# Two attention stages, layer norms and a capacity-limited top-1 MoE layer

A Trainium2 kernel in raw Bass, and a series of changes to it. Each change is traced through the code, then its result is given.

The kernel walks 64 tiles of 128 tokens, each in two halves of 8 heads and 12 groups `k`. Within a half, Pool adds `negm` and the causal mask to a score group in `prob`, ScalarE takes `Exp`, VectorE multiplies by v, and TensorE sums the groups into `acc_d` and `acc_n` through identity matmuls. Stages of the preceding tile (projections, layer norms, the second attention, gating and experts) run in the same periods through the PSUM bank `post` (the experts also through `pre`) and store three rows per token to `scratch`. A last loop over 16 blocks of 4 tiles applies `keep` and the final norms. Order between and within engines comes from counted semaphore waits written by hand.

## The inputs

The reference program's inputs, by name, type and shape:

~~~text
L0_attn_x: float32 [8, 1024, 256]
L0_attn_Wq: float32 [256, 1024]
L0_attn_bq: float32 [1024]
L0_attn_Wk: float32 [256, 1024]
L0_attn_bk: float32 [1024]
L0_attn_Wv: float32 [256, 1024]
L0_attn_bv: float32 [1024]
L0_attn_Wo: float32 [1024, 256]
L0_attn_bo: float32 [256]
L0_ffn_in_proj_w: float32 [768, 256]
L0_ffn_in_proj_b: float32 [768]
L0_ffn_out_proj_w: float32 [256, 256]
L0_ffn_out_proj_b: float32 [256]
L0_ffn_ln1_g: float32 [256]
L0_ffn_ln1_b: float32 [256]
L0_ffn_ln2_g: float32 [256]
L0_ffn_ln2_b: float32 [256]
L0_ffn_wg: float32 [256, 8]
L0_ffn_w1: float32 [8, 256, 1024]
L0_ffn_b1: float32 [8, 1024]
L0_ffn_w2: float32 [8, 1024, 256]
L0_ffn_b2: float32 [8, 256]
~~~

## The kernel

This version passes the check below. Parts that the changes do not touch are left out, as marked.

~~~python
from contextlib import ExitStack
import concourse.bass as bass
from concourse import mybir
F32 = mybir.dt.float32
BF16 = mybir.dt.bfloat16
ALU = mybir.AluOpType
ACT = mybir.ActivationFunctionType
AX = mybir.AxisListType
P = 128
B, S, D = 8, 1024, 256
NB = P // B
T = S // NB
CH = D // P
H, C = 16, 64
HID = H * C
HH = H // 2
HC = HH * C
MH = 4
E, FF = 8, 1024
FC = FF // P
CAP = B * S // E
EPS = 1e-5
NEG = -1e30
SPLIT = 52
ROWS = C - SPLIT
GROUPS = [(j, 4) for j in range(0, 44, 4)] + [(44, 8)]
NG = len(GROUPS)
SLOTS, VSLOTS = 4, 3
RB = 4
NRB = ROWS // RB
assert NG % SLOTS == 0 and NG % VSLOTS == 0 and ROWS == NG and GROUPS[-1][0] + GROUPS[-1][1] == SPLIT
FT = 4
def size(g):
    j0, nj = GROUPS[g]
    return nj * HH * (SPLIT - j0)
def build(nc, x, Wq, bq, Wk, bk, Wv, bv, Wo, bo, in_w, in_b, out_w, out_b, g1, be1, g2, be2, wg, w1, b1, w2, b2, out):
    with ExitStack() as ctx:
        def sb(name, shape, dt=F32):
            return ctx.enter_context(nc.sbuf_tensor("sb_" + name, shape, dt))
        def ps(name):
            return ctx.enter_context(nc.psum_tensor("ps_" + name, [P, 512], F32))
        def sems(names):
            return [ctx.enter_context(nc.semaphore(n)) for n in names.split()]
# ... lines 44 to 49 left out
        BO = 3 * HID
        BV, BOUT, BE = BO + D, BO + 2 * D, BO + 3 * D
        NBIAS = BE + E * D
        bias3 = sb("bias3", [3, NBIAS], BF16)
        bias_qk = sb("bias_qk", [P, 4])
        b1T = sb("b1T", [P, FC, E])
        b1c = sb("b1c", [P, FC, 3])
        ones3 = sb("ones3", [3, P], BF16)
        ident = sb("ident", [P, P])
        same_n = sb("same_n", [P, P])
        earlier = sb("earlier", [P, P], BF16)
        entry = sb("entry", [P, P], BF16)
        before = sb("before", [P, P], BF16)
        gains = sb("gains", [P, 4, D])
        scan_max = sb("scan_max", [P, HC])
        scan_min = sb("scan_min", [P, HC])
        first_of = sb("first_of", [P, E])
        NJ = max(nj for _, nj in GROUPS)
        causal = sb("causal", [P, NJ, NJ])
        minus_half = sb("minus_half", [P, FT])
        minus_later = sb("minus_later", [3, 2])
        x_in = sb("x_in", [P, D])
        xT = sb("xT", [P, CH, P])
        x_res = sb("x_res", [P, D])
        k8 = [sb(f"k8_{i}", [P, HC]) for i in range(2)]
        negm = [sb(f"negm_{i}", [P, HC]) for i in range(2)]
        qrow = [sb(f"qrow_{i}", [P, HH, ROWS]) for i in range(2)]
        kmax = sb("kmax", [P, HC])
        kmin = sb("kmin", [P, HC])
        arena = sb("arena", [P, sum(size(i) for i in range(SLOTS)) + sum(size(i) for i in range(VSLOTS))])
        prow = sb("prow", [P, ROWS, HH, C])
        drow = [sb(f"drow_{i}", [P, HH, ROWS]) for i in range(2)]
        nrow = sb("nrow", [P, HH, ROWS])
        rden = sb("rden", [P, HH, C])
        attn = sb("attn", [P, HH, C])
        attnT = sb("attnT", [P, HID // P, P])
        r1 = sb("r1", [P, D])
        x2 = sb("x2", [P, D])
        x2T = sb("x2T", [P, CH, P])
        qkT = sb("qkT", [P, 4, P])
        v2 = sb("v2", [P, D])
        sc = sb("sc", [P, MH, P])
        nmx = sb("nmx", [P, MH])
        den2 = sb("den2", [P, MH])
        rden2 = sb("rden2", [P, MH])
        pT = sb("pT", [P, MH, P])
        o2 = sb("o2", [P, D])
        o2T = sb("o2T", [P, CH, P])
# ... lines 98 to 136 left out
        scratch = nc.dram_tensor("scratch", [T, P, 3, D], F32, kind="Internal").ap()
        (consts_ready, loaded_w, loaded_bias, loaded_raw, loaded_gain, loaded_e0, loaded_e1, raw_ps, raw_sb,
         w1T_ps, w1T_sb, b1c_ready, we_ps, we_sb, bias_ready, rows_zero, pool_seq, dve_seq) = sems(
            "consts_ready loaded_w loaded_bias loaded_raw loaded_gain loaded_e0 loaded_e1 raw_ps raw_sb "
            "w1T_ps w1T_sb b1c_ready we_ps we_sb bias_ready rows_zero pool_seq dve_seq")
        (x_loaded, xT_ps, xT_sb, k_ps, k_sb, q_ready, v_ready, kscan, mprod, m_ready, qrow_ready,
         b_done, a_added, a_done, p_done, e_done, d_done, f_done, row_done, rowe_done, rowf_done,
         recip_done, finish_done) = sems(
            "x_loaded xT_ps xT_sb k_ps k_sb q_ready v_ready kscan mprod m_ready qrow_ready "
            "b_done a_added a_done p_done e_done d_done f_done row_done rowe_done rowf_done "
            "recip_done finish_done")
        (at_ps, at_sb, wo_ps, res_loaded, r_done, ln_stats, ln_mean, var_ready, rstd_ready, x2_done, x2_stored,
         x2T_ps, x2T_sb, qk_ps, qk_sb, v2_ps, v2_sb, sc_even, sc_ps, sc_masked, max_done, exp2_done, pT_ps, pT_sb,
         pv2_ps, rden2_done, o2_done, o2T_ps, o2T_sb, out_ps, y1_norm, y1_gain, y1_done, y1_stored, y1T_ps, y1T_sb,
         gate_ps, logit_done, lmax_done, shifted_done, lsum_done, first_done, fmax_done, chosen_done, gate_done,
         moe_ps, z_added, z_stored) = sems(
            "at_ps at_sb wo_ps res_loaded r_done ln_stats ln_mean var_ready rstd_ready x2_done x2_stored "
            "x2T_ps x2T_sb qk_ps qk_sb v2_ps v2_sb sc_even sc_ps sc_masked max_done exp2_done pT_ps pT_sb "
            "pv2_ps rden2_done o2_done o2T_ps o2T_sb out_ps y1_norm y1_gain y1_done y1_stored y1T_ps y1T_sb "
            "gate_ps logit_done lmax_done shifted_done lsum_done first_done fmax_done chosen_done gate_done "
            "moe_ps z_added z_stored")
        (rank_ps, rank_seq, keep_done, tiles_loaded0, tiles_loaded1, fin_seq, fin_var, fin_rstd, fin_out,
         out_stored0, out_stored1) = sems(
            "rank_ps rank_seq keep_done tiles_loaded0 tiles_loaded1 fin_seq fin_var fin_rstd fin_out "
            "out_stored0 out_stored1")
        loaded_e = [loaded_e0, loaded_e1]
        tiles_loaded = [tiles_loaded0, tiles_loaded1]
        out_stored = [out_stored0, out_stored1]
        xt = x.rearrange("l (t n) d -> t l n d", n=NB)
        outt = out.rearrange("l (t n) d -> t l n d", n=NB)
        def tile_of(ap, i):
            if isinstance(i, int):
                return ap[i]
            sub = ap[bass.ds(i, 1)]
            return sub.rearrange("a p c d -> (a p) c d")
        def by_head(ap, w=C):
            return ap.rearrange("p (h c) -> p h c", c=w)
        def group(buf, g):
            j0, nj = GROUPS[g]
            return buf[:, 0:size(g)].rearrange("p (j h i) -> p j h i", j=nj, h=HH)
        def row(ap):
            return ap.rearrange("(a n) -> a n", a=1)
        PLAN = [
# ... lines 180 to 184 left out
        def stages(half, k, old, post_tile, next_half):
            for name in PLAN[half].get(k, []):
                if next_half if name.startswith("pre") else old if name in ("fin", "at") else post_tile:
                    yield name
        def all_periods(eng, period):
            period(0, 0, new=True, old=False, post_tile=False, next_half=True)
            period(0, 1, new=True, old=True, post_tile=False, next_half=True)
            with eng.Fori(1, T - 1) as t:
                period(t, 0, new=True, old=True, post_tile=True, next_half=True)
                period(t, 1, new=True, old=True, post_tile=True, next_half=True)
            period(T - 1, 0, new=True, old=True, post_tile=True, next_half=True)
            period(T - 1, 1, new=True, old=True, post_tile=True, next_half=False)
            period(T, 0, new=False, old=True, post_tile=True, next_half=False)
            period(T, 1, new=False, old=False, post_tile=True, next_half=False)
        def behind(t, half, k, lag):
            if k >= lag:
                return t, half, k - lag
            return (t, 0, k - lag + NG) if half else (t - 1, 1, k - lag + NG)
        def halves(t, half):
            return t * 2 + half
        def nth(t, half, g):
            return t * (2 * NG) + (half * NG + g + 1)
        def wait(eng, sem, value):
            if not isinstance(value, int) or value > 0:
                eng.wait_ge(sem, value)
        block = ctx.enter_context(nc.Block())
        @block.sync
        def _(sp):
# ... lines 213 to 225 left out
            for i, src in enumerate((g1, be1, g2, be2)):
                sp.dma_start(gains[:, i, :], row(src).broadcast_to([P, D])).then_inc(loaded_gain, 16)
            sp.wait_ge(raw_sb, 6)
            for e in range(2):
# ... lines 230 to 237 left out
            def period(t, half, new, old, post_tile, next_half):
                if half == 0 and new and next_half and not (isinstance(t, int) and t == T - 1):
                    sp.wait_ge(xT_ps, t + 1)
                    sp.dma_start(x_in[:], tile_of(xt, t + 1)).then_inc(x_loaded, 16)
                if not post_tile:
                    return
                if half == 0:
                    wait(sp, r_done, t * 2 - 2)
                    sp.dma_start(x_res[:], tile_of(xt, t - 1)).then_inc(res_loaded, 16)
                    sp.wait_ge(x2_done, t)
                    sp.dma_start(tile_of(scratch, t - 1)[:, 0, :], x2[:]).then_inc(x2_stored, 16)
                else:
                    sp.wait_ge(y1_done, t)
                    sp.dma_start(tile_of(scratch, t - 1)[:, 1, :], y1[:]).then_inc(y1_stored, 16)
                    sp.wait_ge(z_added, t * 8)
                    sp.dma_start(tile_of(scratch, t - 1)[:, 2, :], z[:]).then_inc(z_stored, 16)
# ... lines 254 to 258 left out
            def load(i, b):
                sp.dma_start(last[i].rearrange("p f c d -> p f (c d)"),
                             scratch[bass.ds(b * FT, FT)].rearrange("t p c d -> p t (c d)")).then_inc(tiles_loaded[i], 16)
            def store(i, b):
                sp.wait_ge(fin_out, b + 1)
                for f in range(FT):
                    sp.dma_start(tile_of(outt, b * FT + f), last[i][:, f, 0, :]).then_inc(out_stored[i], 16)
# ... lines 266 to 274 left out
            for i in range(2):
                sp.wait_ge(out_stored[i], 16 * FT * (T // FT // 2))
        @block.gpsimd
        def _(pool):
            done = [0]
            def link(ins):
                ins.then_inc(pool_seq, 1)
                done[0] += 1
                pool.wait_ge(pool_seq, done[0])
            link(nc.gpsimd.memset(ident[:], 1.0))
            link(nc.gpsimd.affine_select(out=ident[:], in_=ident[:], compare_op=ALU.is_equal, fill=0.0, base=0,
                                         pattern=[[-1, P]], channel_multiplier=1))
            link(nc.gpsimd.memset(same_n[:], NEG))
            for l in range(-(B - 1), B):
                link(nc.gpsimd.affine_select(out=same_n[:], in_=same_n[:], compare_op=ALU.not_equal, fill=0.0,
                                             base=l * NB, pattern=[[-1, P]], channel_multiplier=1))
            blocks = [m[:].rearrange("p (l n) -> p l n", n=NB) for m in (entry, before)]
            link(nc.gpsimd.memset(entry[:], 1.0))
            link(nc.gpsimd.affine_select(out=blocks[0], in_=blocks[0], compare_op=ALU.is_ge, fill=0.0, base=0,
                                         pattern=[[-NB, B], [0, NB]], channel_multiplier=1))
            link(nc.gpsimd.affine_select(out=blocks[0], in_=blocks[0], compare_op=ALU.is_ge, fill=0.0, base=NB - 1,
                                         pattern=[[NB, B], [0, NB]], channel_multiplier=-1))
            link(nc.gpsimd.affine_select(out=earlier[:], in_=entry[:], compare_op=ALU.is_ge, fill=0.0, base=-1,
                                         pattern=[[1, P]], channel_multiplier=-1))
            link(nc.gpsimd.memset(before[:], 1.0))
            link(nc.gpsimd.affine_select(out=blocks[1], in_=blocks[1], compare_op=ALU.is_ge, fill=0.0, base=-1,
                                         pattern=[[NB, B], [0, NB]], channel_multiplier=-1))
            link(nc.gpsimd.memset(minus_later[:], -1.0))
            for part in range(2):
                link(nc.gpsimd.affine_select(out=minus_later[:, part:part + 1], in_=minus_later[:, part:part + 1],
                                             compare_op=ALU.is_ge, fill=0.0, base=-1 - part, pattern=[[0, 1]],
                                             channel_multiplier=1))
            link(nc.gpsimd.memset(minus_half[:], -0.5))
            link(nc.gpsimd.memset(causal[:], 0.0))
            link(nc.gpsimd.affine_select(out=causal[:], in_=causal[:], compare_op=ALU.is_ge, fill=NEG, base=0,
                                         pattern=[[-1, NJ], [1, NJ]], channel_multiplier=0))
            nc.gpsimd.memset(ones3[:], 1.0).then_inc(consts_ready, 1)
            pool.wait_ge(bias_ready, 2)
            nc.gpsimd.memset(prow[:], 0.0).then_inc(rows_zero, 1)
            def period(t, half, new, old, post_tile, next_half):
                for k in range(NG):
                    if new:
                        n, (j0, nj) = nth(t, half, k), GROUPS[k]
                        p = group(prob[k % SLOTS], k)
                        if k == 0:
                            pool.wait_ge(m_ready, halves(t, half) + 1)
                        pool.wait_ge(b_done, n)
                        nc.gpsimd.tensor_tensor(
                            p, p, by_head(negm[half][:])[:, :, j0:SPLIT].unsqueeze(1).broadcast_to([P, nj, HH, SPLIT - j0]),
                            ALU.add).then_inc(a_added, 1)
                        pool.wait_ge(a_added, n)
                        corner = p[:, :, :, 0:nj]
                        nc.gpsimd.tensor_tensor(corner, corner, causal[:, 0:nj, 0:nj].unsqueeze(2).broadcast_to([P, nj, HH, nj]),
                                                ALU.add).then_inc(a_done, 1)
                    for name in stages(half, k, old, post_tile, next_half):
                        if name in ("r", "r2"):
                            pool.wait_ge(var_ready, t * 2 - (1 if name == "r" else 0))
                            nc.gpsimd.tensor_tensor(rstd[:], var[:], minus_half[:, 0:1], ALU.pow).then_inc(rstd_ready, 1)
            all_periods(pool, period)
            with pool.Fori(0, T // FT) as b:
                for i in range(2):
                    pool.wait_ge(fin_var, b * 2 + (i + 1))
                    nc.gpsimd.tensor_tensor(rstd4[:], var4[:], minus_half[:], ALU.pow).then_inc(fin_rstd, 1)
        @block.tensor
        def _(pe):
            mm = nc.tensor.matmul
            banks = q_ps + v_ps + [acc_d, acc_n]
            pe.wait_ge(consts_ready, 1)
            pe.wait_ge(loaded_raw, 64)
            for i in range(4):
                src, r0 = (in_w_raw, 2 * i) if i < 3 else (out_w_raw, 0)
                for r in range(2):
                    for c in range(CH):
# ... lines 348 to 376 left out
            def bias(bank, at, n):
                mm(bank[:, 0:n], ones3[:], bias3[:, at:at + n], start=True, stop=False)
            def project(bank, half, which):
                bias(bank, which * HID + half * HC, HC)
                for c in range(CH):
                    ins = mm(bank[:], xT[:, c, :], wqkv[:, c, which, half * HC:(half + 1) * HC], start=False, stop=(c == CH - 1))
                return ins
# ... lines 384 to 408 left out
            def sums(t, half, g):
                (j0, nj), n = GROUPS[g], nth(t, half, g)
                if g == 0:
                    wait(pe, finish_done, halves(t, half))
                for acc, buf, ready, done in ((acc_d, prob[g % SLOTS], p_done, d_done), (acc_n, pv[g % VSLOTS], e_done, f_done)):
                    pe.wait_ge(ready, n)
                    for j in range(nj):
                        ins = mm(by_head(acc[:])[:, :, j0:SPLIT], ident[:], group(buf, g)[:, j], start=(g == 0 and j == 0),
                                 stop=(g == NG - 1 and j == nj - 1), skip_group_check=True)
                    ins.then_inc(done, 1)
            def transposes(bank, src, n, done):
                for c in range(n):
                    ins = nc.tensor.transpose(bank[:, c * P:(c + 1) * P], src(c), ident[:])
                ins.then_inc(done, 1)
            def work(name, t, half):
                if name == "at":
                    pe.wait_ge(finish_done, halves(t, half))
                    if half == 0:
                        wait(pe, z_added, t * 8 - 8)
                    else:
                        wait(pe, o2T_sb, t)
                    transposes(post, lambda c: attn[:].rearrange("p h c -> p (h c)")[:, c * P:(c + 1) * P], 4, at_ps)
                if name == "wo":
                    pe.wait_ge(at_sb, t * 2)
                    bias(post, BO, D)
                    for c in range(HID // P):
                        ins = mm(post[:, 0:D], attnT[:, c, :], wo[:, c, :], start=False, stop=(c == HID // P - 1))
                    ins.then_inc(wo_ps, 1)
                if name == "x2":
                    pe.wait_ge(x2_done, t)
                    transposes(post, lambda c: x2[:, c * P:(c + 1) * P], CH, x2T_ps)
                if name == "qk":
                    pe.wait_ge(x2T_sb, t)
                    for m in range(4):
                        for c in range(CH):
                            ins = mm(post[:, m * P:(m + 1) * P], winT[:, c, m * P:(m + 1) * P], x2T[:, c, :],
                                     start=(c == 0), stop=(c == CH - 1))
                    ins.then_inc(qk_ps, 1)
                if name == "v2":
                    pe.wait_ge(qk_sb, t)
                    bias(post, BV, D)
                    for c in range(CH):
                        ins = mm(post[:, 0:D], x2T[:, c, :], winT[:, c, 2 * D:3 * D], start=False, stop=(c == CH - 1))
                    ins.then_inc(v2_ps, 1)
                if name == "sc":
                    pe.wait_ge(v2_sb, t)
                    for a in (0, 64):
                        if a:
                            pe.wait_ge(sc_even, t)
                        for m in range(2):
                            h = 2 * m + a // 64
                            ins = mm(post[:, h * P:(h + 1) * P], qkT[a:a + 64, m, :], qkT[a:a + 64, 2 + m, :],
                                     start=True, stop=True)
                        ins.then_inc(sc_ps if a else sc_even, 1)
                if name == "pT":
                    pe.wait_ge(exp2_done, t)
                    transposes(post, lambda h: sc[:, h, :], MH, pT_ps)
                if name == "pv2":
                    pe.wait_ge(pT_sb, t)
                    for h in range(MH):
                        ins = mm(post[:, h * 64:(h + 1) * 64], pT[:, h, :], v2[:, h * 64:(h + 1) * 64], start=True, stop=True)
                    ins.then_inc(pv2_ps, 1)
                if name == "o2T":
                    pe.wait_ge(o2_done, t)
                    transposes(post, lambda c: o2[:, c * P:(c + 1) * P], CH, o2T_ps)
                if name == "out":
                    pe.wait_ge(o2T_sb, t)
                    wait(pe, at_sb, t * 2 + 1 if not (isinstance(t, int) and t == T) else 2 * T)
                    bias(post, BOUT, D)
                    for c in range(CH):
                        ins = mm(post[:, 0:D], o2T[:, c, :], woutT[:, c, :], start=False, stop=(c == CH - 1))
                    ins.then_inc(out_ps, 1)
                if name == "y1T":
                    pe.wait_ge(y1_done, t)
                    transposes(post, lambda c: y1[:, c * P:(c + 1) * P], CH, y1T_ps)
                if name == "gate":
                    pe.wait_ge(y1T_sb, t)
                    for c in range(CH):
                        ins = mm(post[:, 0:E], y1T[:, c, :], wgate[:, c, :], start=(c == 0), stop=(c == CH - 1))
                    ins.then_inc(gate_ps, 1)
                if name in ("moe0", "moe1"):
                    m = int(name[3])
                    for i, bank in enumerate((post, pre)):
# ... lines 492 to 496 left out
                        else:
                            wait(pe, k_sb, halves(t, half) + 1 if not (isinstance(t, int) and t >= T - 1) else 2 * T)
                        bias(bank, BE + c4 * 512, 512)
                        for c in range(CH):
# ... lines 501 to 507 left out
            def period(t, half, new, old, post_tile, next_half):
                for k in range(NG):
                    if new if k >= 3 else old:
                        sums(*behind(t, half, k, 3))
                    for name in stages(half, k, old, post_tile, next_half):
                        prepare(name, t, half)
                        work(name, t, half)
# ... lines 515 to 518 left out
            for m, bank in zip((earlier, entry, before), (q_ps[0], q_ps[1], v_ps[0])):
                mm(bank[:], m[:], chosen[:].rearrange("p t e -> p (t e)"), start=True, stop=True).then_inc(rank_ps, 1)
        @block.scalar
        def _(act):
# ... lines 523 to 535 left out
            with act.Fori(0, E // 2) as pair:
                e0 = pair * 2
                for i in range(2):
                    for b in range(4):
                        act.wait_ge(w1T_ps, e0 * 4 + (4 * i + b + 1))
                        nc.scalar.copy(w1T[:, 2 * b:2 * b + 2, :].rearrange("p f (c n) -> p f c n", n=P),
                                       banks[b][:].rearrange("p (f c n) -> p f c n", f=2, c=CH)).then_inc(w1T_sb, 1)
                    nc.scalar.copy(b1c[:], b1T[:, :, bass.ds(e0 + i, 1)].broadcast_to([P, FC, 3])).then_inc(b1c_ready, 1)
                    act.wait_ge(we_ps, e0 + (i + 1))
                    for c in range(CH):
                        nc.scalar.copy(we[:, c, bass.ds((e0 + i) * D, D)], [acc_d, acc_n][c][:, 0:D])
                    nc.scalar.copy(bias_raw[:, bass.ds((e0 + i) * D + BE, D)], post[0:3, 0:D]).then_inc(we_sb, 1)
            def copy_out(ps_sem, n, dst, src, done):
                act.wait_ge(ps_sem, n)
                nc.scalar.copy(dst, src).then_inc(done, 1)
# ... lines 551 to 560 left out
            def work(name, t):
                if name == "exp2":
                    act.wait_ge(max_done, t)
                    for h in range(MH):
                        ins = go(sc[:, h, :], sc[:, h, :], ACT.Exp, bias=nmx[:, h:h + 1], accum_out=den2[:, h:h + 1])
                    ins.then_inc(exp2_done, 1)
                if name == "x2":
                    copy_out(x2T_ps, t, x2T[:].rearrange("p c n -> p (c n)"), post[:, 0:D], x2T_sb)
                if name == "v2":
                    copy_out(v2_ps, t, v2[:], post[:, 0:D], v2_sb)
                if name == "pT":
                    copy_out(pT_ps, t, pT[:].rearrange("p h n -> p (h n)"), post[:], pT_sb)
                if name == "o2T":
                    copy_out(o2T_ps, t, o2T[:].rearrange("p c n -> p (c n)"), post[:, 0:D], o2T_sb)
                if name == "y1T":
                    copy_out(y1T_ps, t, y1T[:].rearrange("p c n -> p (c n)"), post[:, 0:D], y1T_sb)
                if name == "gate":
                    act.wait_ge(shifted_done, t)
                    go(expd[:], shifted[:], ACT.Exp, accum_out=lsum[:]).then_inc(lsum_done, 1)
# ... lines 580 to 582 left out
            def period(t, half, new, old, post_tile, next_half):
                for k in range(NG):
                    if new if k >= 1 else old:
                        te, he, g = behind(t, half, k, 1)
                        act.wait_ge(a_done, nth(te, he, g))
                        p = prob[g % SLOTS]
                        go(p, p, ACT.Exp).then_inc(p_done, 1) if size(g) == p.shape[1] else \
                            go(p[:, 0:size(g)], p[:, 0:size(g)], ACT.Exp).then_inc(p_done, 1)
                    if new:
                        n, i = halves(t, half), SPLIT + k
                        if k == 0:
                            act.wait_ge(k_sb, n + 1)
                            act.wait_ge(qrow_ready, n + 1)
                            act.wait_ge(m_ready, n + 1)
                            wait(act, finish_done, n - 1)
                        if k % RB == 0:
                            wait(act, rowf_done, n * NRB - NRB + (k // RB + 1))
                        for h in range(HH):
                            ins = go(prow[:, k, h, 0:i + 1], k8[half][:, h * C:h * C + i + 1], ACT.Exp,
                                     bias=negm[half][:, h * C + i:h * C + i + 1], scale=qrow[half][:, h, k:k + 1],
                                     accum_out=drow[half][:, h, k:k + 1])
                        ins.then_inc(row_done, 1)
                    for name in stages(half, k, old, post_tile, next_half):
                        if name == "at":
                            c0 = 4 * (1 - half)
                            if half == 1:
                                wait(act, wo_ps, t)
                            copy_out(at_ps, halves(t, half), attnT[:, c0:c0 + 4, :].rearrange("p c n -> p (c n)"), post[:], at_sb)
                        prepare(name, t, half)
                        work(name, t)
            all_periods(act, period)
        @block.vector
        def _(dve):
            tt, stt, ts = nc.vector.tensor_tensor, nc.vector.scalar_tensor_tensor, nc.vector.tensor_scalar
            done = [0]
            def link(ins):
                ins.then_inc(dve_seq, 1)
                done[0] += 1
                dve.wait_ge(dve_seq, done[0])
# ... lines 622 to 628 left out
            def split(a, b):
                link(nc.vector.tensor_copy(bias3[:, a:b], bias_raw[:, a:b]))
                for part in range(2):
                    link(stt(out=bias_raw[:, a:b], in0=bias3[:, a:b], scalar=minus_later[:, part:part + 1], in1=bias_raw[:, a:b],
                             op0=ALU.mult, op1=ALU.add))
                    ins = nc.vector.tensor_copy(bias3[:, a:b], bias_raw[:, a:b])
                    if part == 0:
                        link(ins)
                return ins
# ... lines 638 to 651 left out
            def prepare(name, t, half):
                tn, hn = (t, 1) if half == 0 else (t + 1, 0)
                n = halves(tn, hn)
                if name == "pre_k":
                    dve.wait_ge(k_sb, n + 1)
                    nc.vector.tensor_tensor_scan(kmax[:], scan_max[:], k8[hn][:], 0.0, ALU.add, ALU.max).then_inc(kscan, 1)
                    nc.vector.tensor_tensor_scan(kmin[:], scan_min[:], k8[hn][:], 0.0, ALU.add, ALU.min).then_inc(kscan, 1)
                if name == "pre_q":
                    dve.wait_ge(q_ready, n + 1)
# ... lines 661 to 665 left out
                if name == "pre_m":
                    dve.wait_ge(mprod, n * 2 + 2)
                    wait(dve, a_added, nth(t, half, 0) - 1)
                    tt(negm[hn][:], kmax[:], kmin[:], ALU.min).then_inc(m_ready, 1)
            def product(t, half, g):
                (j0, nj), n = GROUPS[g], nth(t, half, g)
# ... lines 672 to 681 left out
            def times_v(t, half, g):
                (j0, nj), n = GROUPS[g], nth(t, half, g)
                w = SPLIT - j0
                if g == 0:
                    dve.wait_ge(v_ready, halves(t, half) + 1)
                dve.wait_ge(p_done, n)
                wait(dve, f_done, n - VSLOTS)
                tt(group(pv[g % VSLOTS], g), group(prob[g % SLOTS], g),
                   by_head(v_ps[half][:])[:, :, j0:j0 + nj].rearrange("p h j -> p j h").unsqueeze(3).broadcast_to([P, nj, HH, w]),
                   ALU.mult).then_inc(e_done, 1)
            def rows_times_v(t, half, b):
                dve.wait_ge(v_ready, halves(t, half) + 1)
                dve.wait_ge(row_done, halves(t, half) * ROWS + (b + 1) * RB)
                p = prow[:, b * RB:(b + 1) * RB]
                tt(p, p, by_head(v_ps[half][:]).unsqueeze(1).broadcast_to([P, RB, HH, C]), ALU.mult).then_inc(rowe_done, 1)
            def rows_sum(t, half, b):
                dve.wait_ge(rowe_done, halves(t, half) * NRB + (b + 1))
                nc.vector.tensor_reduce(nrow[:, :, b * RB:(b + 1) * RB].rearrange("p h r -> p r h"),
                                        prow[:, b * RB:(b + 1) * RB], AX.X, ALU.add).then_inc(rowf_done, 1)
            def finish(t, half):
                n = halves(t, half)
                other = 1 - half
                dve.wait_ge(d_done, n * NG)
                dve.wait_ge(f_done, n * NG)
                dve.wait_ge(rowf_done, n * NRB)
                wait(dve, at_ps, n - 1)
                nc.vector.reciprocal(rden[:, :, 0:SPLIT], by_head(acc_d[:])[:, :, 0:SPLIT])
                nc.vector.reciprocal(rden[:, :, SPLIT:C], drow[other][:]).then_inc(recip_done, 1)
                dve.wait_ge(recip_done, n)
                tt(attn[:, :, 0:SPLIT], by_head(acc_n[:])[:, :, 0:SPLIT], rden[:, :, 0:SPLIT], ALU.mult)
                tt(attn[:, :, SPLIT:C], nrow[:], rden[:, :, SPLIT:C], ALU.mult).then_inc(finish_done, 1)
            def layer_stats(n):
                dve.wait_ge(r_done, n)
                nc.vector.bn_stats(st[:], r1[:]).then_inc(ln_stats, 1)
                dve.wait_ge(ln_stats, n)
                nc.vector.memset(var[:], EPS)
                nc.vector.bn_aggr(mv[:], st[:]).then_inc(ln_mean, 1)
                dve.wait_ge(ln_mean, n)
                tt(var[:], mv[:, 1:2], var[:], ALU.add).then_inc(var_ready, 1)
            def work(name, t):
                if name == "r":
                    dve.wait_ge(wo_ps, t)
                    dve.wait_ge(res_loaded, t * 16)
                    tt(r1[:], post[:, 0:D], x_res[:], ALU.add).then_inc(r_done, 1)
                    layer_stats(t * 2 - 1)
                if name == "x2":
                    dve.wait_ge(rstd_ready, t * 2 - 1)
                    wait(dve, x2_stored, t * 16 - 16)
                    ts(x2[:], r1[:], mv[:, 0:1], rstd[:], ALU.subtract, ALU.mult).then_inc(x2_done, 1)
                if name == "qk":
                    dve.wait_ge(qk_ps, t)
                    tt(qkT[:], post[:].rearrange("p (m n) -> p m n", m=4), bias_qk[:].unsqueeze(2).broadcast_to([P, 4, P]),
                       ALU.add).then_inc(qk_sb, 1)
                if name == "sc":
                    dve.wait_ge(sc_ps, t)
                    stt(out=sc[:], in0=post[:].rearrange("p (h n) -> p h n", h=MH), scalar=0.125,
                        in1=same_n[:].unsqueeze(1).broadcast_to([P, MH, P]), op0=ALU.mult, op1=ALU.add).then_inc(sc_masked, 1)
                    dve.wait_ge(sc_masked, t)
                    nc.vector.tensor_reduce(nmx[:], sc[:], AX.X, ALU.max, negate=True).then_inc(max_done, 1)
                if name == "pT":
                    dve.wait_ge(exp2_done, t)
                    nc.vector.reciprocal(rden2[:], den2[:]).then_inc(rden2_done, 1)
                if name == "pv2":
                    dve.wait_ge(pv2_ps, t)
                    dve.wait_ge(rden2_done, t)
                    tt(by_head(o2[:]), by_head(post[:, 0:D]), rden2[:].unsqueeze(2).broadcast_to([P, MH, 64]), ALU.mult).then_inc(o2_done, 1)
                if name == "r2":
                    dve.wait_ge(out_ps, t)
                    tt(r1[:], post[:, 0:D], x2[:], ALU.add).then_inc(r_done, 1)
                    layer_stats(t * 2)
                if name == "y1":
                    dve.wait_ge(rstd_ready, t * 2)
                    wait(dve, y1_stored, t * 16 - 16)
                    ts(y1[:], r1[:], mv[:, 0:1], rstd[:], ALU.subtract, ALU.mult).then_inc(y1_norm, 1)
                    dve.wait_ge(y1_norm, t)
                    tt(y1[:], y1[:], gains[:, 0, :], ALU.mult).then_inc(y1_gain, 1)
                    dve.wait_ge(y1_gain, t)
                    tt(y1[:], y1[:], gains[:, 1, :], ALU.add).then_inc(y1_done, 1)
                if name == "gate":
                    dve.wait_ge(gate_ps, t)
                    nc.vector.tensor_copy(logit[:], post[:, 0:E]).then_inc(logit_done, 1)
                    dve.wait_ge(logit_done, t)
                    nc.vector.tensor_reduce(lmax[:], logit[:], AX.X, ALU.max).then_inc(lmax_done, 1)
                    dve.wait_ge(lmax_done, t)
                    ts(shifted[:], logit[:], lmax[:], None, ALU.subtract).then_inc(shifted_done, 1)
                    dve.wait_ge(shifted_done, t)
                    stt(out=first[:], in0=shifted[:], scalar=0.0, in1=first_of[:], op0=ALU.is_ge, op1=ALU.mult).then_inc(first_done, 1)
                    dve.wait_ge(first_done, t)
                    nc.vector.tensor_reduce(fmax[:], first[:], AX.X, ALU.max).then_inc(fmax_done, 1)
                    dve.wait_ge(lsum_done, t)
                    nc.vector.reciprocal(lrec[:], lsum[:])
                    dve.wait_ge(fmax_done, t)
                    at_tile = chosen[:, t - 1, :] if isinstance(t, int) else \
                        chosen[:].rearrange("p t e -> p (t e)")[:, bass.ds((t - 1) * E, E)]
                    ts(at_tile, first[:], fmax[:], None, ALU.is_equal).then_inc(chosen_done, 1)
                    dve.wait_ge(chosen_done, t)
                    ts(gate[:], first[:], fmax[:], lrec[:], ALU.is_equal, ALU.mult).then_inc(gate_done, 1)
                if name in ("moe0", "moe1"):
                    m = int(name[3])
# ... lines 781 to 797 left out
            def period(t, half, new, old, post_tile, next_half):
                for k in range(NG):
                    if new:
                        product(t, half, k)
                    if k == 1 and old:
                        rows_times_v(*behind(t, half, 0, 1)[:2], NRB - 1)
                    if k in (5, 9) and new:
                        rows_times_v(t, half, (k - 5) // 4)
                    if new if k >= 3 else old:
                        times_v(*behind(t, half, k, 3))
                    if k == 1 and old:
                        rows_sum(*behind(t, half, 0, 1)[:2], NRB - 1)
                    if k in (5, 9) and new:
                        rows_sum(t, half, (k - 5) // 4)
                    for name in stages(half, k, old, post_tile, next_half):
                        if name == "fin":
                            finish(t, half)
                        prepare(name, t, half)
                        work(name, t)
            all_periods(dve, period)
            done[0] = 0
            def rlink(ins):
                ins.then_inc(rank_seq, 1)
                done[0] += 1
                dve.wait_ge(rank_seq, done[0])
            def by_expert(ap):
                return ap.rearrange("p (t e) -> p e t", e=E)
            restart, count, total, rank = k8[0], kmax, kmin, k8[1]
            rlink(nc.vector.memset(restart[:], 1.0))
            rlink(nc.vector.memset(by_head(restart[:], T)[:, :, 0:1], 0.0))
            dve.wait_ge(rank_ps, 3)
            rlink(nc.vector.tensor_copy(by_head(count[:], T), by_expert(q_ps[1][:])))
            rlink(nc.vector.tensor_tensor_scan(total[:], restart[:], count[:], 0.0, ALU.mult, ALU.add))
            rlink(tt(total[:], total[:], count[:], ALU.subtract))
            rlink(tt(by_head(rank[:], T), by_expert(q_ps[0][:]), by_head(total[:], T), ALU.add))
            rlink(nc.vector.tensor_reduce(first[:], by_expert(v_ps[0][:]), AX.X, ALU.add))
            rlink(tt(by_head(rank[:], T), by_head(rank[:], T), first[:].unsqueeze(2).broadcast_to([P, E, T]), ALU.add))
            rlink(stt(out=by_head(total[:], T), in0=by_head(rank[:], T), scalar=float(CAP),
                      in1=by_expert(chosen[:].rearrange("p t e -> p (t e)")), op0=ALU.is_lt, op1=ALU.mult))
            nc.vector.tensor_reduce(keep[:], total[:].rearrange("p (e t) -> p t e", e=E), AX.X, ALU.add).then_inc(keep_done, 1)
            dve.wait_ge(keep_done, 1)
            PER = 10
            with dve.Fori(0, T // FT // 2) as pair:
                for i in range(2):
                    b = pair * 2 + i
                    buf = last[i]
                    X, Y, Z = (buf[:, :, c, :] for c in range(3))
                    seq = [0]
                    def flink(ins):
                        ins.then_inc(fin_seq, 1)
                        seq[0] += 1
                        dve.wait_ge(fin_seq, b * PER + seq[0])
                    def stats(nth_time):
                        for f in range(FT):
                            ins = nc.vector.bn_stats(st4[:, f, :], Z[:, f, :])
                        flink(ins)
                        nc.vector.memset(var4[:], EPS)
                        for f in range(FT):
                            ins = nc.vector.bn_aggr(mv4[:, f, :], st4[:, f, :])
                        flink(ins)
                        tt(var4[:], mv4[:, :, 1], var4[:], ALU.add).then_inc(fin_var, 1)
                        dve.wait_ge(fin_rstd, b * 2 + nth_time)
                    dve.wait_ge(tiles_loaded[i], pair * 16 + 16)
                    flink(nc.vector.tensor_copy(keep4[i][:], keep[:, bass.ds(b * FT, FT)]))
                    for f in range(FT):
                        ins = stt(out=Z[:, f, :], in0=Z[:, f, :], scalar=keep4[i][:, f:f + 1], in1=Y[:, f, :],
                                  op0=ALU.mult, op1=ALU.add)
                    flink(ins)
                    stats(1)
                    for f in range(FT):
                        ins = ts(Z[:, f, :], Z[:, f, :], mv4[:, f, 0:1], rstd4[:, f:f + 1], ALU.subtract, ALU.mult)
                    flink(ins)
                    flink(tt(Z, Z, gains[:, 2, :].unsqueeze(1).broadcast_to([P, FT, D]), ALU.mult))
                    flink(tt(Z, Z, gains[:, 3, :].unsqueeze(1).broadcast_to([P, FT, D]), ALU.add))
                    flink(tt(Z, Z, X, ALU.add))
                    stats(2)
                    for f in range(FT):
                        ins = ts(X[:, f, :], Z[:, f, :], mv4[:, f, 0:1], rstd4[:, f:f + 1], ALU.subtract, ALU.mult)
                    ins.then_inc(fin_out, 1)
_INS = ["L0_attn_x", "L0_attn_Wq", "L0_attn_bq", "L0_attn_Wk", "L0_attn_bk", "L0_attn_Wv", "L0_attn_bv", "L0_attn_Wo",
        "L0_attn_bo", "L0_ffn_in_proj_w", "L0_ffn_in_proj_b", "L0_ffn_out_proj_w", "L0_ffn_out_proj_b", "L0_ffn_ln1_g",
        "L0_ffn_ln1_b", "L0_ffn_ln2_g", "L0_ffn_ln2_b", "L0_ffn_wg", "L0_ffn_w1", "L0_ffn_b1", "L0_ffn_w2", "L0_ffn_b2"]
def kernel(**inputs):
    import numpy as _np
    import concourse.bacc as _bacc
    from concourse import mybir as _mybir
    from concourse.bass_utils import run_bass_kernel_spmd as _run
    nc = _bacc.Bacc("TRN2", target_bir_lowering=False, num_devices=1)
    arrays, args = {}, []
    for name in _INS:
        a = _np.ascontiguousarray(inputs[name])
        arrays[f"in_{name}_dram"] = a
        args.append(nc.dram_tensor(f"in_{name}_dram", a.shape, _mybir.dt.from_np(a.dtype), kind="ExternalInput").ap())
    args.append(nc.dram_tensor("out_0_dram", (B, S, D), _mybir.dt.float32, kind="ExternalOutput").ap())
# ... lines 892 to 895 left out
~~~

## The check

Each version is built for the chip and then run in the instruction-level simulator with its race detector on. The run must end, and the outputs must be finite and agree with the reference within bounds. A version can fail by a data race (a PSUM bank conflict among them), a semaphore race, a deadlock, NaN or inf, wrong values, a read of memory that it has not written, or a refusal by the build. The simulator fills memory that was never written with NaN and refuses most reads of bytes that still belong to an earlier tile.

## Change 1, to the kernel above

~~~diff
--- before.py
+++ after.py
@@ -64,8 +64,6 @@
         scan_max = sb("scan_max", [P, HC])
         scan_min = sb("scan_min", [P, HC])
         first_of = sb("first_of", [P, E])
-        NJ = max(nj for _, nj in GROUPS)
-        causal = sb("causal", [P, NJ, NJ])
         minus_half = sb("minus_half", [P, FT])
         minus_later = sb("minus_later", [3, 2])
         x_in = sb("x_in", [P, D])
@@ -305,10 +303,8 @@
                                              compare_op=ALU.is_ge, fill=0.0, base=-1 - part, pattern=[[0, 1]],
                                              channel_multiplier=1))
             link(nc.gpsimd.memset(minus_half[:], -0.5))
-            link(nc.gpsimd.memset(causal[:], 0.0))
-            link(nc.gpsimd.affine_select(out=causal[:], in_=causal[:], compare_op=ALU.is_ge, fill=NEG, base=0,
-                                         pattern=[[-1, NJ], [1, NJ]], channel_multiplier=0))
             nc.gpsimd.memset(ones3[:], 1.0).then_inc(consts_ready, 1)
+            masked = pool.to_reg(NEG)
             pool.wait_ge(bias_ready, 2)
             nc.gpsimd.memset(prow[:], 0.0).then_inc(rows_zero, 1)
             def period(t, half, new, old, post_tile, next_half):
@@ -324,8 +320,8 @@
                             ALU.add).then_inc(a_added, 1)
                         pool.wait_ge(a_added, n)
                         corner = p[:, :, :, 0:nj]
-                        nc.gpsimd.tensor_tensor(corner, corner, causal[:, 0:nj, 0:nj].unsqueeze(2).broadcast_to([P, nj, HH, nj]),
-                                                ALU.add).then_inc(a_done, 1)
+                        nc.gpsimd.affine_select(out=corner, in_=corner, compare_op=ALU.is_ge, fill=masked, base=0,
+                                                pattern=[[-1, nj], [0, HH], [1, nj]], channel_multiplier=0).then_inc(a_done, 1)
                     for name in stages(half, k, old, post_tile, next_half):
                         if name in ("r", "r2"):
                             pool.wait_ge(var_ready, t * 2 - (1 if name == "r" else 0))
~~~

The change drops the `causal` buffer and its setup, and masks `corner` with an in-place `affine_select` that fills from a register `masked`, set once before the periods. Two things are to be checked: whether the pattern over `corner` keeps exactly the entries with i at or above j for every head, and whether `masked` still holds `NEG` at each use inside the `Fori` loop.

`corner` is `p[:, :, :, 0:nj]` with dims j, h, i, where j and i both count from `j0`. The pattern `[[-1, nj], [0, HH], [1, nj]]` with `base=0` and `channel_multiplier=0` evaluates i - j at each element, and its 0 step gives the same value for all 8 heads. `ALU.is_ge` keeps i - j >= 0 and fills the rest, and columns past `nj` lie above every j of the group. The in-place read follows `pool.wait_ge(a_added, n)`, so the `negm` addition has landed. `a_done` still rises once per group, as `act.wait_ge(a_done, nth(te, he, g))` counts. A filled -1e30 becomes 0 under `Exp`.

`masked = pool.to_reg(NEG)` stands on Pool ahead of `all_periods(pool, period)`, and its user is a Pool instruction as well. The Pool program is printed whole, and after that line it holds loops, waits, one `memset`, `tensor_tensor` and `affine_select`, none of which assigns `masked`. All 64 × 2 × 12 = 1536 uses, the 62 loop trips included, therefore fill with `NEG`.

Verdict: it passes the check.

Result: the version passed the check.

## Change 2, to the kernel above

~~~diff
--- before.py
+++ after.py
@@ -714,10 +714,9 @@
                 dve.wait_ge(r_done, n)
                 nc.vector.bn_stats(st[:], r1[:]).then_inc(ln_stats, 1)
                 dve.wait_ge(ln_stats, n)
-                nc.vector.memset(var[:], EPS)
                 nc.vector.bn_aggr(mv[:], st[:]).then_inc(ln_mean, 1)
                 dve.wait_ge(ln_mean, n)
-                tt(var[:], mv[:, 1:2], var[:], ALU.add).then_inc(var_ready, 1)
+                ts(var[:], mv[:, 1:2], EPS, None, ALU.add).then_inc(var_ready, 1)
             def work(name, t):
                 if name == "r":
                     dve.wait_ge(wo_ps, t)
~~~

The change removes the `memset` of `var` from `layer_stats` and adds `EPS` to the variance as an immediate of `ts`. Two things are to be checked: whether the `ts` write of `var` comes after Pool's previous `pow` read of `var` has completed, and whether `ts` with `EPS` and `None` gives the variance plus `EPS` from a completed `mv`.

Pool reads `var` in `nc.gpsimd.tensor_tensor(rstd[:], var[:], minus_half[:, 0:1], ALU.pow)`, whose completion raises `rstd_ready`. Call 2t of `layer_stats` follows `dve.wait_ge(out_ps, t)`. That count descends through `o2T_sb`, `o2_done`, `pT_sb`, `exp2_done`, `sc_ps`, `v2_sb`, `qk_sb` and `x2T_sb` from `x2_done` t, and the `ts` raising it waited for `rstd_ready` 2t - 1. Call 2t + 1 belongs to tile t + 1 and follows its wait on `res_loaded`. SP issues that load in its next period, behind its own `sp.wait_ge(y1_done, t)`, and stage `y1` waited for `rstd_ready` 2t. Each `pow` has completed before the next write of `var`.

`ts` is `tensor_scalar`, and `ts(shifted[:], logit[:], lmax[:], None, ALU.subtract)` shows `None` standing for an absent second scalar. `EPS` is an fp32 immediate added to `mv[:, 1:2]`, the same column as before. `bn_aggr` raises `ln_mean` once per call, and `dve.wait_ge(ln_mean, n)` with n the call's number precedes the `ts`. `mv` is complete, and `var_ready` still rises once per call.

Verdict: it passes the check.

Result: the version passed the check.

## Change 3, to the kernel above

~~~diff
--- before.py
+++ after.py
@@ -305,10 +305,8 @@
                                              compare_op=ALU.is_ge, fill=0.0, base=-1 - part, pattern=[[0, 1]],
                                              channel_multiplier=1))
             link(nc.gpsimd.memset(minus_half[:], -0.5))
-            link(nc.gpsimd.memset(causal[:], 0.0))
-            link(nc.gpsimd.affine_select(out=causal[:], in_=causal[:], compare_op=ALU.is_ge, fill=NEG, base=0,
-                                         pattern=[[-1, NJ], [1, NJ]], channel_multiplier=0))
             nc.gpsimd.memset(ones3[:], 1.0).then_inc(consts_ready, 1)
+            masked = pool.to_reg(NEG)
             pool.wait_ge(bias_ready, 2)
             nc.gpsimd.memset(prow[:], 0.0).then_inc(rows_zero, 1)
             def period(t, half, new, old, post_tile, next_half):
~~~

The change removes the `memset` and `affine_select` that fill `causal`, and adds a register `masked` set to `NEG`, while the `tensor_tensor` on `corner` stays as printed. Two things are to be checked: whether `causal` has been written with the mask before the `corner` addition reads it, and whether the `link` waits on `pool_seq` match the increments issued.

The two removed lines are `nc.gpsimd.memset(causal[:], 0.0)` and the `affine_select` with `out=causal[:]`, which together wrote the mask. `causal` is still allocated by `sb("causal", [P, NJ, NJ])`, and the Pool program, printed whole, now holds no instruction that has it as output. In the first period at k = 0 Pool passes `m_ready` and `b_done`, adds `negm`, passes `pool.wait_ge(a_added, n)`, and then issues the addition on `corner`. Its second input is `causal[:, 0:nj, 0:nj]` with `nj` = 4, so 4 × 4 entries per partition are read that the program has not written. `masked` receives `NEG`, but no Pool instruction uses it.

Each `link` raises `pool_seq` by 1 and waits for `done[0]`, which rises in the same call. Dropping two calls takes the setup from 30 increments and a last wait for 30 to 28 and 28, so no wait hangs. Pool therefore leaves its setup, enters the periods, and its first `corner` addition reads the never-written `causal`.

Verdict: it reads memory that it has not written, or goes out of bounds.

Result: the version read memory that it had not written, or went out of bounds.

~~~text
RuntimeError: Attempt to read data for sbuf tensor sb_causal (id: 26) accessed memory that's uninitialized
~~~
